# A change to a kernel

A Trainium2 kernel in raw Bass. Each change is traced through the code before it is run; then its result is given, and at the end why.

## The inputs

From the reference program:

~~~python
kernel_name = 'mk_xattn_ffn_d4_seqx_r8_913e8e'
~~~

The reference program's inputs, by name, type and shape:

~~~text
x: float32 [8, 256, 128]
ctx_1024: float32 [8, 64, 128]
L0_xattn_Wq: float32 [128, 128]
L0_xattn_Wkv: float32 [128, 16]
L0_xattn_Wo: float32 [128, 128]
L0_ffn_norm_g: float32 [128]
L0_ffn_norm_b: float32 [128]
L0_ffn_slot_g: float32 [128]
L0_ffn_slot_b: float32 [128]
L0_ffn_scale: float32 [1]
L0_ffn_slot_embeds: float32 [16, 64, 128]
L0_ffn_Wg: float32 [16, 128, 256]
L0_ffn_bg: float32 [16, 256]
L0_ffn_Wu: float32 [16, 128, 256]
L0_ffn_bu: float32 [16, 256]
L0_ffn_Wd: float32 [16, 256, 128]
L0_ffn_bd: float32 [16, 128]
L1_xattn_w_sim: float32 [384]
L1_xattn_b_sim: float32 [1]
L1_xattn_W_qv: float32 [512, 128]
L1_xattn_b_qv: float32 [128]
L1_ffn_gate_w: float32 [64, 128]
L1_ffn_gate_bias: float32 [64]
L1_ffn_Wg: float32 [64, 88, 128]
L1_ffn_Wu: float32 [64, 88, 128]
L1_ffn_Wd: float32 [64, 128, 88]
L1_ffn_Sg: float32 [176, 128]
L1_ffn_Su: float32 [176, 128]
L1_ffn_Sd: float32 [128, 176]
L2_xattn_Wq_w: float32 [128, 128]
L2_xattn_Wq_b: float32 [128]
L2_xattn_Wk_w: float32 [128, 128]
L2_xattn_Wk_b: float32 [128]
L2_xattn_Wv_w: float32 [128, 128]
L2_xattn_Wv_b: float32 [128]
L2_ffn_router_w: float32 [8, 128]
L2_ffn_w1: float32 [128, 1536]
L2_ffn_w2: float32 [1536, 128]
L3_xattn_Wk: float32 [128, 128]
L3_xattn_Wv: float32 [128, 128]
L3_xattn_bv: float32 [128]
L3_xattn_Wq: float32 [128, 128]
L3_xattn_bq: float32 [128]
L3_xattn_Wo: float32 [128, 128]
L3_xattn_bo: float32 [128]
L3_ffn_w1: float32 [512, 128]
L3_ffn_conv_w: float32 [512, 1, 3]
L3_ffn_conv_b: float32 [512]
L3_ffn_w2: float32 [128, 512]
~~~

## The kernel

This version passes the check below. Parts that the changes do not touch are left out, as marked.

~~~python
from contextlib import ExitStack
import concourse.bass as bass
from concourse import mybir
ALU = mybir.AluOpType
ACT = mybir.ActivationFunctionType
AX = mybir.AxisListType
F32 = mybir.dt.float32
BF16 = mybir.dt.bfloat16
F32R = mybir.dt.float32r
P = 128
B, N, D = 8, 256, 128
C = 64
T = B * N
NT = T // P
TB = N // P
NG = NT // 4
H0, HD = 16, D // 16
E0, S0, F0 = 16, 64, 256
ES = E0 * S0
# ... lines 20 to 26 left out
E2 = 8
# ... lines 28 to 31 left out
EPS = 1e-5
MAGIC = 1.5 * 2.0 ** 23
# ... lines 34 to 39 left out
STEPS0 = 2 * E0
def build_program(nc, A, out):
    with ExitStack() as ctx:
# ... lines 43 to 46 left out
        psum = ctx.enter_context(nc.psum_tensor("psum", [P, 8, 512], F32))
        X = sb("X", [P, NT, D])
        xn = sb("xn", [P, NT, D])
        xnT = sb("xnT", [P, T])
# ... lines 51 to 58 left out
        mv = sb("mv", [P, NT, 2])
        veps = sb("veps", [P, NT])
# ... lines 61 to 73 left out
        w1f = seT[:, 0:HID3]
        w2f = seT[:, HID3:2 * HID3].rearrange("p (c o) -> p c o", c=NC3)
        slot_gs = sb("slot_gs", [P, 2])
        ebias = sb("ebias", [P, E0, 5])
# ... lines 78 to 86 left out
        rw2 = sb("rw2", [P, E2])
# ... lines 88 to 126 left out
        def bank(k):
            return psum[:, k, :]
# ... lines 129 to 148 left out
        slotsT = carve(E0, B, S0)
# ... lines 150 to 221 left out
        pr2 = carve(NT, E2)
        best2 = carve(NT, 8)
        rest2 = carve(NT, E2)
        cw2 = carve(NT, E2)
        rs2 = carve(2, NT)
        cpk = carve(NT, 3 * E2, dt=BF16)
        cT = carve(T, dt=BF16)
# ... lines 229 to 247 left out
        w2q = carve(NC3, D, dt=BF16)
        convB = carve(4, HID3)
        taken[0] = 20000
        w3f = carve(3, HID3)
# ... lines 252 to 267 left out
        w2_in = sem("w2_in")
# ... lines 269 to 272 left out
        xh_hi = sem("xh_hi")
        xh_lo = sem("xh_lo")
# ... lines 275 to 282 left out
        x_done = sem("x_done")
        ln_var = sem("ln_var")
        ln_rstd = sem("ln_rstd")
        ln_xn = sem("ln_xn")
# ... lines 287 to 351 left out
        rl_mm = sem("rl_mm")
        rl_sig = sem("rl_sig")
        rw_done = sem("rw_done")
        rw_tp = sem("rw_tp")
        rw_sb = sem("rw_sb")
# ... lines 357 to 383 left out
        wq_done = sem("wq_done")
# ... lines 385 to 391 left out
        w3_made = sem("w3_made")
# ... lines 393 to 412 left out
        def norm_half(q, half):
            return xall[:, half, 512 * q:512 * q + 512]
# ... lines 415 to 443 left out
        REST = ["wqv", "gw1", "sgT", "suT", "sdT", "wq2", "wk2", "wv2", "rw2", "wq3", "wk3", "wv3", "wo3", "w1f", "w2f"]
        @block.sync
        def _(sp):
# ... lines 447 to 464 left out
            for dst, name in ((wqv, "wqv"), (gw1, "gw1"), (sgT, "sgT"), (suT, "suT"), (sdT, "sdT"), (wq2, "wq2"), (wk2, "wk2"),
                              (wv2, "wv2"), (rw2, "rw2"), (wq3, "wq3"), (wk3, "wk3"), (wv3, "wv3"), (wo3, "wo3")):
# ... lines 467 to 478 left out
            sp.dma_start(w1f, A["w1f"]).then_inc(w_rest, 16)
            sp.dma_start(w2f, A["w2f"]).then_inc(w_rest, 16)
            with sp.Fori(1, E0 // 2 - 1) as i:
# ... lines 482 to 485 left out
            load_edn(E0 - 1, 1, STEPS0 - 4)
            sp.wait_ge(x_done, 2 * NT)
# ... lines 488 to 498 left out
            sp.dma_start(w2all, A["w2"]).then_inc(w2_in, 16)
# ... lines 500 to 505 left out
            sp.wait_ge(x_done, 4 * NT)
            sp.wait_ge(w2_in, 16)
            sp.dma_start(convB, A["conv"].partition_broadcast(P)).then_inc(w2_in, 16)
            ot = out.rearrange("(t p) d -> p t d", p=P)
            for g in range(NG):
                sp.wait_ge(x_done, 7 * NT + 4 * g + 4)
# ... lines 512 to 514 left out
        def _(pool):
            step = [0]
            def then(ins):
                step[0] += 1
                ins.then_inc(pool_step, 1)
                pool.wait_ge(pool_step, step[0])
            pool.memset(neghalf[:, :], -0.5)
            pool.memset(epst[:, :], EPS)
# ... lines 523 to 525 left out
            pool.affine_select(out=ident[:, :], in_=ident[:, :], compare_op=ALU.not_equal, fill=1.0, base=0,
# ... lines 527 to 530 left out
                                    pattern=[[-HD, H0]], channel_multiplier=1))
            then(pool.affine_select(out=headmask[:, :], in_=headmask[:, :], compare_op=ALU.is_ge, fill=0.0, base=HD - 1,
                                    pattern=[[HD, H0]], channel_multiplier=-1))
            then(pool.tensor_tensor(rowmask[:, :], headmask[:, 0:H0 // 2], headmask[:, H0 // 2:H0], ALU.add))
            pool.memset(vstrip, 0.0)
            then(pool.memset(ostrip, 0.0))
            for par in range(2):
                for r in range(2):
                    at = 16 * par + HD * r
                    last = pool.memset(ostrip[C * r:C * r + C, par, at:at + HD], 1.0)
            last.then_inc(consts, 1)
            pool.wait_ge(consts, 2)
            pool.tensor_copy(identb[:, :], ident[:, :])
# ... lines 544 to 549 stand in the diff
                    if g >= 1 and not applied_behind(L, g - 1):
                        pool.wait_ge(ln_xn, NG * L + g)
                    if L == 1:
                        pool.wait_ge(ln_tp, g + 1)
                    then(pool.tensor_tensor(xn[:, s, :], X[:, s, :], wide(mv[:, s, 0:1], 4, D), ALU.subtract))
                    pool.tensor_tensor(xn[:, s, :], xn[:, s, :], wide(rstd[:, s].unsqueeze(2), 4, D), ALU.mult).then_inc(ln_xn, 1)
            def gate_up0_low(n, k, f):
                pool.wait_ge(wgu_hi, n + 1)
                pool.tensor_tensor(wgu_pair(f, 1), egu_part(k, f), wgu_pair(f, 0).bitcast(F32), ALU.subtract).then_inc(wgu_lo, 1)
            def experts0_low():
                gate_up0_low(0, 0, 0)
                def shifted(b, j):
                    if j == 0:
                        pool.wait_ge(row_sb, b + 1)
                    part = logit_part(b, 2 * j, 2)
                    pool.tensor_tensor(part, part, wide(shift_row(b).unsqueeze(1), 2, N), ALU.subtract).then_inc(pt_shifted, 1)
# ... lines 566 to 575 left out
                with pool.Fori(2, E0 // 2 - 1) as i:
                    expert_pair(i)
                expert_pair(E0 // 2 - 1, True)
                for j in range(4):
                    shifted(B - 1, j)
            def gate_up1_low(c, slot):
                pool.wait_ge(wgu_hi, c + 1 + STEPS0)
                pool.tensor_tensor(wgu[:, slot, 1, :], w1gu(slot), wgu[:, slot, 0, :].bitcast(F32), ALU.subtract).then_inc(wgu_lo, 1)
            def down1_low(c, slot):
                pool.wait_ge(wdn_hi, c + 1)
                pool.tensor_tensor(wdn[:, slot, 1, :], w1dn(slot), wdn[:, slot, 0, :].bitcast(F32), ALU.subtract).then_inc(wdn_lo, 1)
            def hidden1_low(n, s):
                pool.wait_ge(hh_hi, n + 1)
                pool.tensor_tensor(hh[:, s % 4, 1, :], h1[:, s % 2, :], hh[:, s % 4, 0, :].bitcast(F32), ALU.subtract).then_inc(hh_lo, 1)
            def experts1_low():
                gate_up1_low(0, 0)
                down1_low(0, 0)
                for m in range(2 * NG):
                    pool.wait_ge(sil_s, m + 1)
                    pool.tensor_tensor(uS[0:I1, m, :], uS[0:I1, m, :], silS[0:I1, m, :], ALU.mult).then_inc(hs_done, 1)
                for q in range(NG):
                    r = slice(4 * q, 4 * q + 4)
                    pool.wait_ge(rw_done, q + 1)
                    pool.tensor_copy(rw[:, r, 1, :], rw[:, r, 0, :]).then_inc(rw_twice, 1)
                for g in range(NG):
                    pool.wait_ge(sd_sb, g + 1)
                    r = slice(4 * g, 4 * g + 4)
                    pool.tensor_tensor(X[:, r, :], X[:, r, :], oT[:, 512 * g:512 * g + 512].rearrange("p (t d) -> p t d", t=4), ALU.add)
# ... lines 604 to 610 left out
                            hidden1_low(j * (4 * RG) + (s - 1), s - 1)
                        if s % 4 == 3 and weights:
                            down1_low(j * RG + ahead, ahead % 2)
                chunk_group(0)
                with pool.Fori(1, NC1 // RG - 1) as j:
                    chunk_group(j)
                chunk_group(NC1 // RG - 1, True)
                hidden1_low(UNITS1 - 1, UNITS1 - 1)
            def hidden2_low(n):
                pool.wait_ge(hh_hi, DONE1 + n + 1)
                pool.tensor_tensor(hh[:, n % 4, 1, :], h2[:, n % 2, :], hh[:, n % 4, 0, :].bitcast(F32), ALU.subtract).then_inc(hh_lo, 1)
            def w2_low(part):
# ... lines 623 to 628 stand in the diff
            def quantised_norm():
                def scaled(g):
                    s = slice(4 * g, 4 * g + 4)
                    pool.wait_ge(qi_done, 2 * g + 1)
                    pool.tensor_tensor(qa[:, s, :], xn[:, s, :], wide(qs3[:, s].unsqueeze(2), 4, D), ALU.mult).then_inc(ln_rstd, 1)
# ... lines 634 to 639 stand in the diff
                        scaled(0)
                    pool.tensor_tensor(xn[:, s, :], xn[:, s, :], wide(rstd[:, s].unsqueeze(2), 4, D), ALU.mult).then_inc(ln_xn, 1)
                    if g >= 2:
                        scaled(g - 1)
                scaled(NG - 1)
            for L in range(LAYERS):
                if L == 7:
                    pool.wait_ge(x_done, NT * 6)
                    edges = xpad[:, :, :].rearrange("p h (b n) -> p h b n", b=B)
                    pool.memset(edges[:, :, :, 0:1].bitcast(F32), 0.0)
                    pool.memset(edges[:, :, :, N + 1:N + 2].bitcast(F32), 0.0)
                    pool.memset(share.bitcast(F32), 1.0 / 32.0).then_inc(pool_made, 1)
                    quantised_norm()
                    continue
                if L == 0:
                    def keys(b):
                        pool.tensor_tensor(kbd[:, b], wide(krep[:, b * C:(b + 1) * C].unsqueeze(1), H0 // 2, C),
                                           wide(rowmask[:, :].unsqueeze(2), H0 // 2, C), ALU.mult).then_inc(kbd_done[1], 1)
# ... lines 658 to 669 left out
                    then(pool.tensor_tensor(slot_n, slot_raw, wide(smv[:, :, 0:1], ES // P, D), ALU.subtract))
                    pool.tensor_tensor(slot_n, slot_n, wide(srstd[:, 1, :].unsqueeze(2), ES // P, D), ALU.mult).then_inc(se_n, 1)
# ... lines 672 to 675 left out
                if L == 1:
                    for k in range(4 * B):
                        pool.wait_ge(brec_done, k + 1)
                        pool.tensor_tensor(qb[:, k % 4], qb[:, k % 4], wide(recB[:, k % 4].unsqueeze(2), 2, N), ALU.mult)\
# ... lines 680 to 683 left out
                    pool.wait_ge(xh_lo, E0)
                    pool.memset(eo[:, :, :, D:D + 1], 1.0).then_inc(pool_made, 1)
                if L == 2:
                    then(pool.memset(sel1, 0.0))
                    per_expert = sel1.rearrange("p a (e i) -> p (a e) i", i=8)
                    then(pool.affine_select(out=per_expert, in_=per_expert, compare_op=ALU.not_equal, fill=1.0, base=0,
                                            pattern=[[-1, E1], [0, 8]], channel_multiplier=1))
                    pool.affine_select(out=per_expert, in_=per_expert, compare_op=ALU.not_equal, fill=1.0, base=-E1,
                                       pattern=[[-1, E1], [0, 8]], channel_multiplier=1).then_inc(pool_made, 1)
                    pool.wait_ge(bt_norm, 1)
                    pool.tensor_tensor(X[:, :, :], X[:, :, :], wide(rows[:, ROW["qv1_b"], :].unsqueeze(1), NT, D), ALU.add)\
                        .then_inc(xbias_done, 1)
                if L == 3:
                    experts1_low()
                if L == 4:
                    pool.wait_ge(x_done, NT * L)
                    then(pool.memset(sel2, 0.0))
                    per_expert = sel2.rearrange("p g (e i) -> p (g e) i", i=P // 4)
                    for part in range(3):
                        last = pool.affine_select(out=per_expert, in_=per_expert, compare_op=ALU.not_equal, fill=1.0, base=-E2 * part,
                                                  pattern=[[-1, E2], [0, P // 4]], channel_multiplier=1)
                        if part < 2:
                            then(last)
# ... lines 707 to 714 stand in the diff
                        pool.wait_ge(w3_hi, k + 1)
                        pool.tensor_tensor(hh[:, k, 1, :], w3f[:, k, :], hh[:, k, 0, :].bitcast(F32), ALU.subtract).then_inc(w3_lo, 1)
        @block.scalar
        def _(act):
            def copy(dst, src):
                return act.activation(dst, src, ACT.Copy)
            def load_table(func):
                act.activation(unused[:, :], epst[:, 0:1], func)
            def ln_evac_group(L, g):
                act.wait_ge(ln_tp, NG * L + g + 1)
                dst = xnT[:, 512 * g:512 * g + 512]
                if L == 1:
# ... lines 727 to 736 left out
            def token_rows(g):
                act.wait_ge(ln_tp, g + 1)
                copy(xnT[:, 512 * g:512 * g + 512], bank(4)).then_inc(ln_xnT, 1)
# ... lines 740 to 850 left out
            with act.Fori(2, E0 // 2 - 1) as i:
                expert_pair(i)
            expert_pair(E0 // 2 - 1, True)
            load_table(ACT.Exp)
            eo_evac(E0 - 2, 0, E0 // 2 - 1)
            eo_evac(E0 - 1, 1)
            combine_exp(0)
            eo_low(E0 // 2 - 2)
            eo_low(E0 // 2 - 1)
# ... lines 860 to 890 left out
            for g in range(NG):
                r = slice(512 * g, 512 * g + 512)
                act.wait_ge(ln_tp, NG * 3 + g + 1)
                copy(xnT[:, r], bank(LN_BANKS[3][g])).then_inc(ln_xnT, 1)
                copy(norm_half(g, 0), bank(LN_BANKS[3][g])).then_inc(xh_hi, 1)
            act.wait_ge(x_done, 3 * NT)
            for hf in range(2):
                act.wait_ge(rl_mm, hf + 1)
                act.activation(sc1[:, 8 * hf:8 * hf + 8, :], bank(hf).rearrange("p (t e) -> p t e", e=E1), ACT.Sigmoid).then_inc(rl_sig, 1)
# ... lines 900 to 919 left out
            gate_up1_high(0, 0, 8 * E0 + 16)
            down1_high(0, 0, 8 * E0 + 16)
# ... lines 922 to 932 left out
            for q in range(NG):
                act.wait_ge(rw_tp, q + 1)
# ... lines 935 to 938 left out
            def chunk_group1(j, last=False):
                for s in range(4 * RG):
# ... lines 941 to 946 left out
                    if s % 4 == 0 and weights:
                        gate_up1_high(j * RG + ahead, ahead % 2, j * (8 * RG) + (8 * E0 + 16 * (ahead // 2) + 16))
                    if s % 4 == 2 and weights:
                        down1_high(j * RG + ahead, ahead % 2, j * (8 * RG) + (8 * E0 + 16 * (ahead // 2) + 16))
# ... lines 951 to 964 left out
            def w2_high(part):
                c = slice(NC2 // 4 * part, NC2 // 4 * (part + 1))
# ... lines 967 to 975 left out
            act.wait_ge(w2_in, 16)
# ... lines 977 to 993 left out
            load_table(ACT.Sigmoid)
            act.wait_ge(qk2_mm, 4)
            act.activation(v3T.rearrange("p b (r j) -> p b r j", r=2), twice(bank(5)), ACT.Identity,
                           bias=cols[:, COL["v3_b"]:COL["v3_b"] + 1]).then_inc(qk2_sb, 1)
            act.wait_ge(qk2_mm, 5)
            copy(kq3, bank(4)).then_inc(qk2_sb, 1)
            for hf in range(2):
                act.wait_ge(v2_mm, 3 + hf)
                copy(vo3[:, B // 2 * hf:B // 2 * (hf + 1), :].rearrange("p b d -> p (b d)"), bank(5 - hf)).then_inc(v2_sb, 1)
            load_table(ACT.Sigmoid)
            for g in range(NG):
                r = slice(512 * g, 512 * g + 512)
# ... lines 1006 to 1022 stand in the diff
            for n in range(UNITS2 - 1):
                hidden2_high(n)
            for q in range(NG):
                if q == 1:
                    hidden2_high(UNITS2 - 1)
                act.wait_ge(down_done, DONE1 + UNITS2 - NG + q + 1)
                copy(o2T[:, 512 * q:512 * q + 512], bank(4 + q)).then_inc(o2_sb, 1)
            act.wait_ge(w3_made, 1)
            for k in range(3):
                copy(hh[:, k, 0, :], w3f[:, k, :]).then_inc(w3_hi, 1)
            copy(cbias, convB[0:C, 3, :]).then_inc(w3_hi, 1)
            load_table(ACT.Exp)
# ... lines 1035 to 1083 left out
        def _(dve):
            step = [0]
            def then(ins):
                step[0] += 1
                ins.then_inc(dve_step, 1)
                dve.wait_ge(dve_step, step[0])
            def ln_stats(L, g):
                ts = range(4 * g, 4 * g + 4)
                if L == 0:
                    dve.wait_ge(x_in[g], 16)
                if L > 0:
                    dve.wait_ge(x_done, NT * (L - 1) + 4 * g + 4)
                for t in ts:
                    last = dve.bn_stats(stats[:, t, :], X[:, t, :])
# ... lines 1098 to 1103 stand in the diff
                    dve.tensor_scalar(veps[:, s], mv[:, s, 1], 1.0 + EPS, EPS * EPS, ALU.mult, ALU.add).then_inc(ln_var, 1)
                else:
                    dve.tensor_scalar(veps[:, s], mv[:, s, 1], EPS, None, ALU.add).then_inc(ln_var, 1)
            def ln_apply(L, g):
                dve.wait_ge(ln_rstd, NG * L + g + 1)
                if g >= 1 and applied_behind(L, g - 1):
                    dve.wait_ge(ln_xn, NG * L + g)
                for t in range(4 * g, 4 * g + 4):
                    last = dve.tensor_scalar(xn[:, t, :], X[:, t, :], mv[:, t, 0:1], rstd[:, t:t + 1], ALU.subtract, ALU.mult)
                last.then_inc(ln_xn, 1)
            def norm_behind(L, t):
                if L == 7 and t == NT - 1:
# ... lines 1116 to 1128 left out
                if t == NT - 1 and L == 3:
                    norm_low(3, 0)
                    norm_low(3, 1)
                if t == NT - 1 and L != 1:
                    ln_apply(L, NG - 1)
            def norm_low(L, g):
                dve.wait_ge(xh_hi, E0 + NG * (L // 2 - 1) + g + 1)
                dve.tensor_tensor(norm_half(g, 1), bank(LN_BANKS[L][g]), norm_half(g, 0).bitcast(F32), ALU.subtract).then_inc(xh_lo, 1)
            def output_groups(L, base):
                for g in range(NG):
                    r = slice(4 * g, 4 * g + 4)
                    dve.wait_ge(ffn_tp, base + g + 1)
                    dve.tensor_tensor(X[:, r, :], bank(g).rearrange("p (t d) -> p t d", t=4), X[:, r, :], ALU.add).then_inc(x_done, 4)
# ... lines 1142 to 1144 left out
            def token_scales(g):
                r = slice(4 * g, 4 * g + 4)
                dve.wait_ge(ln_xn, NG * 7 + g + 1)
                then(dve.tensor_reduce(am3[:, r], xn[:, r, :], AX.X, ALU.max, apply_absolute_value=True))
                then(dve.tensor_scalar(am3[:, r], am3[:, r], 1e-5, None, ALU.max))
                dve.tensor_scalar(rs3[:, r], am3[:, r], 1.0 / 127.0, None, ALU.mult)
                then(dve.reciprocal(qs3[:, r], am3[:, r]))
                dve.tensor_scalar(qs3[:, r], qs3[:, r], 127.0, None, ALU.mult).then_inc(qi_done, 1)
            def token_integers(g):
                r = slice(4 * g, 4 * g + 4)
                dve.wait_ge(ln_rstd, NG * 7 + g + 1)
                then(dve.tensor_scalar(qa[:, r, :], qa[:, r, :], MAGIC, MAGIC + 127.0, ALU.add, ALU.min))
                dve.tensor_scalar(qa[:, r, :], qa[:, r, :], MAGIC - 128.0, MAGIC, ALU.max, ALU.subtract).then_inc(qi_done, 1)
            def token_low(g):
                dve.wait_ge(xq_hi, g + 1)
                dve.tensor_tensor(padded(1, g), bank(2 + g % 2).rearrange("p (b n) -> p b n", b=2), padded(0, g).bitcast(F32), ALU.subtract)\
                    .then_inc(xq_lo, 1)
            def slot_stats():
# ... lines 1163 to 1169 left out
                dve.tensor_scalar(srstd[:, 0, :], smv[:, :, 1], EPS, None, ALU.add).then_inc(se_var, 1)
                dve.tensor_scalar(slot_gs[:, :], cols[:, COL["slot_g"]:COL["slot_g"] + 2], scal[:, 0:1], None, ALU.mult).then_inc(se_n, 1)
# ... lines 1172 to 1175 left out
            dve.tensor_tensor(kbd[:, 0], wide(krep[:, 0:C].unsqueeze(1), H0 // 2, C),
                              wide(rowmask[:, :].unsqueeze(2), H0 // 2, C), ALU.mult).then_inc(kbd_done[0], 1)
            ln_stats(0, 1)
            def bmax(k):
# ... lines 1180 to 1182 left out
                for c in range(2):
                    last = dve.tensor_tensor_reduce(
                        out=logit_part(k // 4, 2 * (k % 4) + c, 1).rearrange("p a n -> p (a n)"), in0=psum[:, k % 3, N * c:N * c + N],
                        in1=wide(zero[:, :], N), scale=-1.0, scalar=3.0e38, op0=ALU.add, op1=ALU.min,
                        accum_out=nmB[:, k % 4, c:c + 1])
                last.then_inc(bmax_done, 1)
            for t in range(NT + 3):
                if t < NT:
# ... lines 1191 to 1195 left out
                    dve.tensor_tensor(simS[:, t % 2], sim, wide(mx0[:, t % 2, :].unsqueeze(2), H0, C), ALU.subtract).then_inc(sim_used, 1)
# ... lines 1197 to 1200 left out
                if 2 <= t <= NT + 1:
# ... lines 1202 to 1204 left out
                    dve.tensor_tensor(y0T[:, u % 2, :], psum[:, 6, 0:P], rden0, ALU.mult).then_inc(y_ready, 1)
                if t >= 3:
                    u = t - 3
                    dve.wait_ge(out_ready, u + 1)
                    dve.tensor_tensor(X[:, u, :], X[:, u, :], psum[:, 7, 0:D], ALU.add).then_inc(x_done, 1)
# ... lines 1210 to 1234 left out
            def slot_halves(e, k):
# ... lines 1236 to 1238 left out
                r = slice(512 * k, 512 * k + 512)
                dve.tensor_copy(xall[:, 0, r], slots_e).then_inc(xh_hi, 1)
                dve.wait_ge(xh_hi, e + 1)
                dve.tensor_tensor(xall[:, 1, r], slots_e, xall[:, 0, r].bitcast(F32), ALU.subtract).then_inc(xh_lo, 1)
            def hidden0(n, e, f):
# ... lines 1244 to 1247 left out
                dve.scalar_tensor_tensor(h0[:, f, :], bank(2 + f), ebias[:, bass.ds(e, 1), 2 + f:3 + f].rearrange("p a b -> p (a b)"),
                                         gel[:, f, :], ALU.add, ALU.mult).then_inc(h0_done, 1)
# ... lines 1250 to 1280 left out
            with dve.Fori(2, E0 // 2 - 1) as i:
                expert_pair(i)
            expert_pair(E0 // 2 - 1, True)
            eo_high(E0 // 2 - 2)
            eo_high(E0 // 2 - 1)
            both = (w1f[:, :], w2f[:, :, :].rearrange("p c o -> p (c o)"))
            def weight_sums():
                dve.wait_ge(w_rest, 16 * (len(REST) + 1))
                for k in range(2):
                    last = dve.tensor_reduce(wsum[:, k:k + 1], both[k], AX.X, ALU.add, apply_absolute_value=True)
                last.then_inc(wsum_done, 1)
            def weight_scales():
                dve.wait_ge(wsum_mm, 1)
                then(dve.tensor_scalar(wm, psum[:, 1, 0:2], 1.0 / (D * HID3), 1e-5, ALU.mult, ALU.max))
                dve.reciprocal(wr, wm).then_inc(wq_done, 1)
            def integer_weights(part):
                k = part % 2
                if part < 2:
                    dve.wait_ge(wq_done, 1)
                    dve.tensor_scalar(both[k], both[k], wr[:, k:k + 1], MAGIC, ALU.mult, ALU.add).then_inc(wq_done, 1)
                elif part < 4:
                    dve.wait_ge(wq_done, k + 2)
                    dve.tensor_scalar(both[k], both[k], MAGIC + 1.0, MAGIC - 1.0, ALU.min, ALU.max).then_inc(wq_done, 1)
# ... lines 1304 to 1316 stand in the diff
                dve.wait_ge(comb_ready, t + 1)
                then(dve.reciprocal(rinvA[:, t:t + 1], psum[:, 2 + t % 4, D:D + 1]))
                dve.scalar_tensor_tensor(X[:, t, :], psum[:, 2 + t % 4, 0:D], rinvA[:, t:t + 1], X[:, t, :], ALU.mult, ALU.add)\
                    .then_inc(x_done, 1)
                norm_behind(2, t)
                if t == 1:
                    dve.wait_ge(w_rest, 16 * (len(REST) + 1))
                    dve.tensor_scalar(cw, ctxT[:, :], cols[:, COL["w_sim3"]:COL["w_sim3"] + 1], cols[:, COL["w_sim1"]:COL["w_sim1"] + 1],
                                      ALU.mult, ALU.add).then_inc(cw_done, 1)
                if t == 11:
                    weight_scales()
            for hf in range(2):
                r = slice(8 * hf, 8 * hf + 8)
# ... lines 1330 to 1334 left out
                dve.tensor_tensor(s1[:, r, :], sim, wide(mx1[:, r].unsqueeze(2), 8, C), ALU.subtract).then_inc(sim_sub, 1)
            for hf in range(2):
                r = slice(8 * hf, 8 * hf + 8)
                dve.wait_ge(sim_exp, hf + 1)
                then(dve.tensor_reduce(den1[:, r], e1[:, r, :], AX.X, ALU.add))
                then(dve.reciprocal(rden1[:, r], den1[:, r]))
                dve.tensor_tensor(e1n[:, r, :], e1[:, r, :], wide(rden1[:, r].unsqueeze(2), 8, C), ALU.mult).then_inc(e1_norm, 1)
# ... lines 1342 to 1346 left out
            dve.tensor_scalar(btn[0:B, :], bt[0:B, :], bsm[0:B, 2:3], None, ALU.mult).then_inc(bt_norm, 1)
            for g in range(NG):
                dve.wait_ge(hq_sb, g + 1)
                dve.tensor_tensor(hq_part(xhT, g), hq_part(hqT, g), hq_part(xnT, g), ALU.mult).then_inc(xh_done, 1)
            def folded(b):
                if b == 0:
                    dve.wait_ge(hc_sb, 1)
                dve.scalar_tensor_tensor(wfold[:, b, :], wqv[:, 3, :], hcT[:, b:b + 1], wqv[:, 0, :], ALU.mult, ALU.add).then_inc(wfold_done, 1)
# ... lines 1355 to 1357 left out
            for t in range(NT):
                dve.wait_ge(qv_ready, t + 1)
                dve.tensor_tensor(X[:, t, :], psum[:, QV_BANKS[t % 4], 0:D], X[:, t, :], ALU.add).then_inc(x_done, 1)
# ... lines 1361 to 1363 left out
            def routing():
                for hf in range(2):
                    r = slice(8 * hf, 8 * hf + 8)
                    dve.wait_ge(rl_sig, hf + 1)
                    last = dve.tensor_tensor(sfc[:, r, :], sc1[:, r, :], wide(gbias[:, :].unsqueeze(1), 8, E1), ALU.add)
# ... lines 1369 to 1376 left out
                for k in (2, 1):
                    x0, x1, y = slice(at, at + k), slice(at + k, at + 2 * k), slice(at + 2 * k, at + 3 * k)
# ... lines 1379 to 1383 left out
                then(dve.tensor_tensor(gs.rearrange("p t g -> p (t g)"), hi[:, :, at], lo[:, :, at], ALU.add))
# ... lines 1385 to 1387 left out
                then(dve.memset(topg[:, :, 4:8], 3.0e38))
                for t in range(NT):
                    last = dve.match_replace(gkeep[:, t, :], topg[:, t, :], gs[:, t, :], -3.0e38)
                then(last)
                then(dve.scalar_tensor_tensor(t1.rearrange("p t (g j) -> p (t g) j", j=8),
                                              wide(gkeep.rearrange("p t g -> p (t g)").unsqueeze(2), NT * G1, 8), -3.0e38,
                                              sfc.rearrange("p t (g j) -> p (t g) j", j=8), ALU.is_equal, ALU.mult))
# ... lines 1395 to 1397 left out
                for t in range(NT):
                    last = dve.match_replace(t2[:, t, :], top8[:, t, :], t1[:, t, :], -3.0e38)
                then(last)
                then(dve.scalar_tensor_tensor(t3, t2, -3.0e38, sc1, ALU.is_equal, ALU.mult))
                then(dve.tensor_reduce(rsum1[:, 0, :], t3, AX.X, ALU.add))
                then(dve.tensor_scalar(rsum1[:, 0, :], rsum1[:, 0, :], 1e-20, 0.4, ALU.add, ALU.mult))
                then(dve.reciprocal(rsum1[:, 1, :], rsum1[:, 0, :]))
                for q in range(NG):
                    r = slice(4 * q, 4 * q + 4)
                    dve.tensor_tensor(rw[:, r, 0, :], t3[:, r, :], wide(rsum1[:, 1, r].unsqueeze(2), 4, E1), ALU.mult).then_inc(rw_done, 1)
            norm_low(3, 2)
            norm_low(3, 3)
            routing()
            for q in range(NG):
                r = slice(512 * q, 512 * q + 512)
                dve.wait_ge(rwr_hi, q + 1)
                dve.tensor_tensor(rwr[E1:P, r], psum[E1:P, 4 + q, :], rwr[E1:P, r].bitcast(F32), ALU.subtract).then_inc(rwr_lo, 1)
# ... lines 1415 to 1418 left out
            def hidden1(n, s):
                k, own = s % 2, slice(512 * (s % 4), 512 * (s % 4) + 512)
                dve.wait_ge(up_ready, n + 1)
                dve.wait_ge(nl_done, n + 1)
                dve.tensor_tensor(bank(2 + k), bank(2 + k), sil[:, k, :], ALU.mult).then_inc(prod_done, 1)
# ... lines 1424 to 1427 left out
                dve.tensor_tensor(h1[:, k, :], bank(2 + k), rwb[:, s // 4, own], ALU.mult).then_inc(hid_done, 1)
# ... lines 1429 to 1438 left out
            def softmax(n, hf):
                r = slice(8 * hf, 8 * hf + 8)
# ... lines 1441 to 1443 left out
                dve.tensor_tensor(s2[:, r, :], sim, wide(mx2[:, r].unsqueeze(2), 8, C), ALU.subtract).then_inc(sim_sub, 1)
            def denominators(n, hf):
                r = slice(8 * hf, 8 * hf + 8)
                dve.wait_ge(sim_exp, 2 * n + hf + 3)
                then(dve.tensor_reduce(den2[:, r], e2[:, r, :], AX.X, ALU.add))
                then(dve.reciprocal(rden2[:, r], den2[:, r]))
            def attended(n, L):
                softmax(n, 0)
                denominators(n, 0)
                for t in range(NT):
                    if t == 4:
                        softmax(n, 1)
                    if t == 8:
                        denominators(n, 1)
                    dve.wait_ge(av2_ready, n * NT + t + 1)
                    dve.scalar_tensor_tensor(X[:, t, :], psum[:, ATTENDED[n] + t % 4, 0:D], rden2[:, t:t + 1], X[:, t, :], ALU.mult, ALU.add)\
# ... lines 1460 to 1478 stand in the diff
            then(dve.tensor_copy(cpk[:, :, 0:E2], cw2))
            then(dve.tensor_tensor(cw2, cw2, cpk[:, :, 0:E2], ALU.subtract))
# ... lines 1481 to 1487 stand in the diff
            for k in range(2):
                dve.wait_ge(rb_sb[k], 2 * RG + 4)
            def weighted2(n):
                dve.wait_ge(up_ready, DONE1 + n + 1)
                if n >= 3:
                    dve.wait_ge(hid_done, DONE1 + n - 2)
                q = n % NG
                dve.scalar_tensor_tensor(v2w[:, n % 3, :], bank(q), 0.0, cB[:, 0 if n < 4 * NG else 1, 512 * q:512 * q + 512], ALU.max, ALU.mult)\
                    .then_inc(prod_done, 1)
            def hidden2(n):
                dve.wait_ge(prod_done, DONE1 + n + 1)
                if n >= 2:
                    dve.wait_ge(hh_hi, DONE1 + n - 1)
                    dve.wait_ge(hh_lo, DONE1 + n - 1)
                dve.scalar_tensor_tensor(h2[:, n % 2, :], bank(n % NG), 0.0, v2w[:, n % 3, :], ALU.max, ALU.mult).then_inc(hid_done, 1)
# ... lines 1503 to 1509 left out
            dve.tensor_tensor(cbias[C // 2:C], convB[C // 2:C, 3, :], cbias[C // 2:C].bitcast(F32), ALU.subtract).then_inc(cb_lo, 1)
            attended(1, 7)
            def quant_scale(q):
                r = slice(2 * q, 2 * q + 2)
# ... lines 1514 to 1517 left out
                dve.tensor_scalar(rs4[:, r], am4[:, r], wm[:, 1:2], 1.0 / 127.0, ALU.mult, ALU.mult)
                dve.tensor_scalar(qs4[:, r], qs4[:, r], 127.0, None, ALU.mult).then_inc(qs4_done, 1)
            def integers(q):
                dve.wait_ge(ga_done, q + 1)
                then(dve.tensor_scalar(ga[:, q % 2], ga[:, q % 2], MAGIC, MAGIC + 127.0, ALU.add, ALU.min))
                if q >= 2:
                    dve.wait_ge(gi_tp, q - 1)
                dve.tensor_scalar(gi[:, q % 2].rearrange("p c n -> p (c n)"), ga[:, q % 2].rearrange("p t n -> p (t n)"),
                                  MAGIC - 128.0, MAGIC, ALU.max, ALU.subtract).then_inc(gi_done, 1)
            def outputs3(q):
                dve.wait_ge(l2_ready, q + 1)
                for k in range(2):
                    t = 2 * q + k
                    dve.scalar_tensor_tensor(X[:, t, :], psum[:, 7, P * k:P * k + P], rs4[:, t:t + 1], X[:, t, :], ALU.mult, ALU.add)\
                        .then_inc(x_done, 1)
# ... lines 1533 to 1546 left out
        def _(pe):
            def mm(dst, lhsT, rhs, start=True, stop=True):
                return pe.matmul(dst, lhsT=lhsT, rhs=rhs, start=start, stop=stop)
# ... lines 1550 to 1553 left out
            def busy(k, n):
                for _ in range(n):
                    mm(psum[:, k, 0:P], ident[:, :], ident[:, :])
            def ln_transpose(L, g):
                if L == 6:
                    busy(4, 7 if g == 1 else 3 if g else 15)
                pe.wait_ge(ln_xn, NG * L + g + 1)
# ... lines 1561 to 1567 left out
                if L == 3 and g == 2:
                    pe.wait_ge(x_done, 2 * NT + NT)
                if L == 3 and g == 3:
                    pe.wait_ge(ln_xnT, NG * L + 1)
                    pe.wait_ge(xh_lo, 1 + E0)
# ... lines 1573 to 1578 left out
            def token_rows(g):
                pe.wait_ge(ln_xn, g + 1)
# ... lines 1581 to 1583 left out
            def queries(g):
                pe.wait_ge(ln_xnT, g + 1)
                mm(bank(4), wq0[:, :], xnT[:, 512 * g:512 * g + 512]).then_inc(q_mm, 1)
            def similarities(t):
# ... lines 1588 to 1592 left out
                for r in range(2):
                    own = slice(C * r, C * r + C)
# ... lines 1595 to 1600 left out
            def values(u):
# ... lines 1602 to 1607 left out
                for k, w in enumerate((vstrip[:, b], ostrip)):
                    for par in range(2):
                        for j in range(4):
                            own, at = slice(32 * j, 32 * j + 32), P * (2 * j + par)
                            last = mm(psum[own, 6, P * k:P * k + P], w[:, par, :], simET[:, u % 2, at:at + P], par == 0, par == 1)
                last.then_inc(av_ready, 1)
            def outputs0(u):
# ... lines 1615 to 1617 left out
                if u >= 1:
                    pe.wait_ge(x_done, u)
                mm(psum[:, 7, 0:D], y0T[:, u % 2, :], wo0[:, :]).then_inc(out_ready, 1)
            def logits_slots(k):
# ... lines 1622 to 1625 left out
                for c in range(2):
                    ch = 2 * j + c
                    last = mm(psum[:, k % 3, N * c:N * c + N], seT[:, P * ch:P * ch + P], xnT[:, N * b:N * b + N])
# ... lines 1629 to 1696 left out
            def slots_part(b, hf, a):
                if a == 0:
# ... lines 1699 to 1701 left out
                    else:
                        pe.wait_ge(x_done, NT)
# ... lines 1704 to 1719 left out
            def gate_up0(n, k, f):
                slots_e = slice(512 * k, 512 * k + 512)
# ... lines 1722 to 1747 left out
            def outputs_T(c):
                pe.wait_ge(eo_sb, c * 2 + 2)
                if not isinstance(c, int) or c < E0 // 2 - 1:
# ... lines 1751 to 1757 left out
            def expert_pair(i):
                for k in range(2):
                    pe.wait_ge(xh_lo, i * 2 + (k + 1))
# ... lines 1761 to 1774 left out
            with pe.Fori(2, E0 // 2) as i:
                expert_pair(i)
            down0(STEPS0 - 2, 1, 0, 8 * E0, E0 - 2)
            down0(STEPS0 - 1, 1, 1, 8 * E0)
            outputs_T(E0 // 2 - 1)
            def sim_rows(q):
# ... lines 1781 to 1784 left out
                if q == 1:
                    pe.wait_ge(wq_done, 1)
                for r in range(2):
                    last = mm(psum[C * r:C * r + C, q % 2, 0:N], cw[:, P * q + C * r:P * q + C * r + C],
                              xnT[:, 512 * q + N * r:512 * q + N * r + N])
                last.then_inc(simT_mm, 1)
            pe.wait_ge(pool_made, 1)
            for t in range(NT):
                b = t // TB
                pe.wait_ge(eo_tok[b // 4], E0 // 2)
                pe.wait_ge(pt_sb, t + 1)
                if t >= 4:
                    pe.wait_ge(x_done, NT + t - 3)
# ... lines 1798 to 1823 left out
            pe.wait_ge(x_done, NT + 14)
# ... lines 1825 to 1827 left out
            busy(6, 9)
# ... lines 1829 to 1832 left out
            busy(6, 9)
# ... lines 1834 to 1837 left out
            for u in range(NT // 2):
                if u % 4 == 0:
                    busy(6, 3)
# ... lines 1841 to 1849 left out
            def attended(b):
                q, r = b // 2, b % 2
                pe.wait_ge(aT_sb, q // 2 + 1)
                own = slice(C * r, C * r + C)
# ... lines 1854 to 1864 left out
            def features(t):
# ... lines 1866 to 1868 left out
                if t >= 4:
                    pe.wait_ge(x_done, 2 * NT + t - 3)
# ... lines 1871 to 1874 left out
            for t in range(NT):
# ... lines 1876 to 1878 left out
                mm(psum[:, QV_BANKS[t % 4], 0:D], xnT[:, P * t:P * t + P], wfold[:, t // TB, :], False, True).then_inc(qv_ready, 1)
            for g in range(NG + 1):
                if g < NG:
                    ln_transpose(3, g)
                if g >= 1:
                    pe.wait_ge(ln_xnT, 3 * NG + g)
                    for t in range(4 * g - 4, 4 * g):
                        last = mm(psum[:, t // 8, E1 * (t % 8):E1 * (t % 8) + E1], xnT[:, P * t:P * t + P], gw1[:, :])
                    if g % 2 == 0:
                        last.then_inc(rl_mm, 1)
            pe.wait_ge(x_done, 3 * NT)
            def shared_gate_up(m):
# ... lines 1891 to 1893 left out
                mm(psum[0:I1, 3 + c, :], sgT[:, I1 * c:I1 * c + I1], xnT[:, 512 * g:512 * g + 512])
                mm(psum[0:I1, 5 + c, :], suT[:, I1 * c:I1 * c + I1], xnT[:, 512 * g:512 * g + 512]).then_inc(sg_ready, 1)
            def gate_up1(n, s, slot):
# ... lines 1897 to 1899 left out
                product(bank(k), lambda h: wgu[:, slot, h, 0:P], lambda h: norm_half(q, h)).then_inc(gate_ready, 1)
                if later(n, 2):
                    pe.wait_ge(hid_done, n - 1)
                product(bank(2 + k), lambda h: wgu[:, slot, h, P:2 * P], lambda h: norm_half(q, h)).then_inc(up_ready, 1)
# ... lines 1904 to 1917 left out
            def routing_rows():
                pe.wait_ge(sd_sb, NG)
                for q in range(NG):
# ... lines 1921 to 1923 left out
                    last.then_inc(rw_tp, 1)
# ... lines 1925 to 1946 left out
            for m in range(2 * NG):
                if m == 0:
                    pe.wait_ge(xh_lo, NG + E0)
# ... lines 1950 to 1952 left out
            pe.wait_ge(rl_sig, 2)
# ... lines 1954 to 1972 left out
            def scores(n, L, hf, kq):
                for t in range(8 * hf, 8 * hf + 8):
                    pe.wait_ge(ln_xnT, NG * L + t // 4 + 1)
                    b, at = t // TB, C * (t % 8)
                    last = mm(psum[:, SCORES[n] + hf, at:at + C], xnT[:, P * t:P * t + P], kq[:, C * b:C * b + C], False, t % 8 == 7)
# ... lines 1978 to 1994 left out
            def attend(n, L, t, vals):
                b, own = t // TB, slice(C * (t % TB), C * (t % TB) + C)
# ... lines 1997 to 1999 left out
                if t >= 4:
                    pe.wait_ge(x_done, L * NT + t - 3)
                mm(psum[:, ATTENDED[n] + t % 4, 0:D], e2T[own, P * b:P * b + P], vals[own, b, :]).then_inc(av2_ready, 1)
            mm(bank(4), wk2[:, :], ctxT[:, :]).then_inc(qk2_mm, 1)
            busy(7, 3)
# ... lines 2005 to 2026 left out
            pairs_T(0, 1)
            mm(bank(5), wv3[:, :], ctxT[:, :]).then_inc(qk2_mm, 1)
            for t in range(8, NT):
                attend(0, 4, t, v2)
                if t == 11:
                    pe.wait_ge(qk2_sb, 3)
                    mm(bank(4), wq3[:, :], k3T).then_inc(qk2_mm, 1)
            for hf in range(2):
                pe.wait_ge(qk2_sb, 4 + hf)
                values(hf, 5 - hf, None, "o3_b")
            for g in range(NG + 1):
                if g < NG:
# ... lines 2039 to 2048 stand in the diff
                if n in (0, UNITS2 // 2):
                    pe.wait_ge(wgu_lo, STEPS0 + NC1 + 1 + n // (UNITS2 // 2))
                if n >= 4:
                    pe.wait_ge(hid_done, DONE1 + n - 3)
# ... lines 2053 to 2060 stand in the diff
                pe.wait_ge(hh_hi, DONE1 + n + 1)
                mm(bank(4 + q), w2part(1, c, 1), hh[:, n % 4, 0, :], c == 0, False)
                mm(bank(4 + q), w2part(0, c, 1), hh[:, n % 4, 0, :], False, False)
                pe.wait_ge(hh_lo, DONE1 + n + 1)
                mm(bank(4 + q), w2part(0, c, 1), hh[:, n % 4, 1, :], False, c == NC2 - 1).then_inc(down_done, 1)
            def combine_rows2():
                pe.wait_ge(rw_done, NG + 1)
                for q in range(2):
                    half = bank(4 + q).bitcast(BF16)
                    for j in range(8):
                        last = pe.transpose(half[0:3 * E2, P * j:P * j + P], cpk[:, 8 * q + j, :], identb[:, :])
                    last.then_inc(rw_tp, 1)
                busy(6, 6)
                pe.wait_ge(pool_made, 3)
                pe.wait_ge(rw_sb, 2)
                for k in range(2 * NG):
# ... lines 2077 to 2079 left out
                    mm(bank(4 + q), sel2[0:3 * E2, e, :], cT[0:3 * E2, 512 * q:512 * q + 512]).then_inc(rb_mm, 1)
                for q in range(2):
                    pe.wait_ge(rb_sb[q], 2 * RG + 4)
                busy(7, 12)
# ... lines 2084 to 2144 left out
            def output3(q):
                pe.wait_ge(gi_sb, q + 1)
                if q:
                    pe.wait_ge(x_done, 7 * NT + 2 * q)
                for k in range(2):
                    for c in range(NC3):
                        last = mm(psum[:, 7, P * k:P * k + P], giT[:, q % 2, NC3 * k + c, :], w2q[:, c, :], c == 0, c == NC3 - 1)
                last.then_inc(l2_ready, 1)
            busy(0, 4)
            tokens_T(0)
            busy(0, 5)
# ... lines 2156 to 2158 left out
            for turn in range(PAIRS + 2):
                if turn == 1:
                    pe.wait_ge(x_done, 7 * NT)
# ... lines 2162 to 2171 left out
def kernel(**inputs):
# ... lines 2173 to 2186 left out
    edn = v["L0_ffn_Wd"].reshape(E0, 2, P, D).transpose(0, 2, 1, 3).reshape(E0, P, 2 * D)
# ... lines 2188 to 2197 left out
    laid = {
# ... lines 2199 to 2225 left out
        "rw2": v["L2_ffn_router_w"].T,
# ... lines 2227 to 2230 left out
        "w1f": v["L3_ffn_w1"].T,
        "w2f": v["L3_ffn_w2"].T.reshape(NC3, P, D).transpose(1, 0, 2),
# ... lines 2233 to 2243 left out
~~~

## The check

Each version is built for the chip and then run in the instruction-level simulator with its race detector on. The run must end, and the outputs must be finite and agree with the reference within bounds. A version can fail by a data race, a semaphore race, a deadlock, NaN or inf, wrong values, a read of memory that it has not written, or a refusal by the build. The simulator fills memory that was never written with NaN and refuses most reads of bytes that still belong to an earlier tile.

## Change 1, to the kernel above

~~~diff
--- before.py
+++ after.py
@@ -544,6 +544,8 @@
             def ln_power(L, g):
                 s = slice(4 * g, 4 * g + 4)
                 pool.wait_ge(ln_var, NG * L + g + 1)
+                if L == 5:
+                    then(pool.tensor_scalar(veps[:, s], mv[:, s, 1], EPS, None, ALU.add))
                 pool.tensor_tensor(rstd[:, s], veps[:, s], neghalf[:, s], ALU.pow).then_inc(ln_rstd, 1)
                 if applied_behind(L, g):
                     pool.wait_ge(ln_rstd, NG * L + g + 1)
@@ -623,6 +625,14 @@
                 c = slice(NC2 // 2 * part, NC2 // 2 * (part + 1))
                 pool.wait_ge(wgu_hi, STEPS0 + NC1 + 1 + part)
                 pool.tensor_tensor(w2r[:, 1, c], w2all[:, c], w2r[:, 0, c].bitcast(F32), ALU.subtract).then_inc(wgu_lo, 1)
+            def layer3_weights():
+                both = (w1f, w2f.rearrange("p c o -> p (c o)"))
+                pool.wait_ge(w2_in, 32)
+                pool.wait_ge(wq_done, 6)
+                for k in range(3):
+                    last = pool.tensor_tensor(w3f[:, k, :], both[0], convB[:, k, :], ALU.mult)
+                last.then_inc(w3_made, 1)
+                pool.tensor_scalar(w2q.rearrange("p c o -> p (c o)"), both[1], MAGIC, None, ALU.subtract)
             def experts2_low():
                 for n in range(UNITS2):
                     hidden2_low(n)
@@ -634,6 +644,7 @@
                 for g in range(NG):
                     s = slice(4 * g, 4 * g + 4)
                     pool.wait_ge(ln_var, NG * 7 + g + 1)
+                    then(pool.tensor_scalar(veps[:, s], mv[:, s, 1], EPS, None, ALU.add))
                     then(pool.tensor_tensor(rstd[:, s], veps[:, s], neghalf[:, s], ALU.pow))
                     then(pool.tensor_tensor(xn[:, s, :], X[:, s, :], wide(mv[:, s, 0:1], 4, D), ALU.subtract))
                     if g == 1:
@@ -707,8 +718,14 @@
                     last.then_inc(pool_made, 1)
                     w2_low(0)
                 if L == 5:
+                    pool.wait_ge(ln_xn, NG * 5 + NG)
+                    for g in range(NG):
+                        r = slice(512 * g, 512 * g + 512)
+                        pool.wait_ge(xh_hi, E0 + NG + g + 1)
+                        pool.tensor_tensor(norm_half(g, 1), xnT[:, r], norm_half(g, 0).bitcast(F32), ALU.subtract).then_inc(xh_lo, 1)
                     pool.wait_ge(rw_done, NG + 1)
                     w2_low(1)
+                    layer3_weights()
                     experts2_low()
                 if L == 6:
                     for k in range(3):
@@ -1006,17 +1023,17 @@
                 act.wait_ge(ln_tp, NG * 5 + g + 1)
                 copy(xnT[:, r], bank(LN_BANKS[5][g])).then_inc(ln_xnT, 1)
                 copy(norm_half(g, 0), bank(LN_BANKS[5][g])).then_inc(xh_hi, 1)
-            act.wait_ge(x_done, 5 * NT)
-            act.wait_ge(rl_mm, 3)
-            act.activation(pr2, psum[:, 0, 256:256 + NT * E2].rearrange("p (t e) -> p t e", e=E2), ACT.Sigmoid).then_inc(rl_sig, 1)
+                if g >= 2:
+                    act.wait_ge(rl_mm, g + 1)
+                    act.activation(pr2[:, 8 * (g - 2):8 * (g - 2) + 8, :], psum[:, g - 2, 256:256 + 8 * E2].rearrange("p (t e) -> p t e", e=E2),
+                                   ACT.Sigmoid).then_inc(rl_sig, 1)
             def hidden2_high(n):
                 act.wait_ge(hid_done, DONE1 + n + 1)
                 if n >= 4:
                     act.wait_ge(down_done, DONE1 + n - 3)
                 copy(hh[:, n % 4, 0, :], h2[:, n % 2, :]).then_inc(hh_hi, 1)
-            for q in range(2):
-                act.wait_ge(rw_tp, NG + q + 1)
-                copy(cT[0:3 * E2, 1024 * q:1024 * q + 1024], bank(4 + q).bitcast(BF16)[0:3 * E2, :]).then_inc(rw_sb, 1)
+            act.wait_ge(rw_tp, NG + 1)
+            copy(cT[0:3 * E2, 0:1024], bank(4).bitcast(BF16)[0:3 * E2, :]).then_inc(rw_sb, 1)
             for k in range(4):
                 act.wait_ge(rb_mm, NG * RG + 2 * k + 1)
                 copy(cB[:, k // 2, 1024 * (k % 2):1024 * (k % 2) + 512], bank(4 + 2 * (k % 2))).then_inc(rb_sb[0], 1)
@@ -1098,6 +1115,9 @@
                 then(last)
                 for t in ts:
                     last = dve.bn_aggr(mv[:, t, :], stats[:, t, :])
+                if L in (5, 7):
+                    last.then_inc(ln_var, 1)
+                    return
                 then(last)
                 s = slice(4 * g, 4 * g + 4)
                 if L == 1:
@@ -1304,13 +1324,6 @@
                 elif part == 4:
                     dve.wait_ge(wq_done, 4)
                     dve.tensor_scalar(both[0], both[0], MAGIC, wm[:, 0:1], ALU.subtract, ALU.mult).then_inc(wq_done, 1)
-            def layer3_weights():
-                dve.wait_ge(w2_in, 32)
-                dve.wait_ge(wq_done, 6)
-                for k in range(3):
-                    last = dve.tensor_tensor(w3f[:, k, :], both[0], convB[:, k, :], ALU.mult)
-                last.then_inc(w3_made, 1)
-                dve.tensor_scalar(w2q.rearrange("p c o -> p (c o)"), both[1], MAGIC, None, ALU.subtract).then_inc(wq_done, 1)
             for t in range(NT):
                 if t == NT // 2:
                     weight_sums()
@@ -1460,19 +1473,21 @@
                         .then_inc(x_done, 1)
                     norm_behind(L, t)
             attended(0, 5)
-            for g in range(NG):
-                norm_low(5, g)
-            dve.wait_ge(rl_sig, 3)
-            for t in range(NT):
-                last = dve.max(best2[:, t, :], pr2[:, t, :])
-            then(last)
-            dve.tensor_tensor(rs2[:, 0, :], best2[:, :, 0], best2[:, :, 1], ALU.add)
-            then(dve.memset(best2[:, :, 2:8], 3.0e38))
+            def two_best(hf):
+                ts, r = range(8 * hf, 8 * hf + 8), slice(8 * hf, 8 * hf + 8)
+                dve.wait_ge(rl_sig, 3 + hf)
+                for t in ts:
+                    last = dve.max(best2[:, t, :], pr2[:, t, :])
+                then(last)
+                then(dve.memset(best2[:, r, 2:8], 3.0e38))
+                for t in ts:
+                    last = dve.match_replace(rest2[:, t, :], best2[:, t, :], pr2[:, t, :], -3.0e38)
+                return last
+            two_best(0)
+            then(two_best(1))
+            then(dve.tensor_tensor(rs2[:, 0, :], best2[:, :, 0], best2[:, :, 1], ALU.add))
             dve.tensor_scalar(rs2[:, 0, :], rs2[:, 0, :], 1e-20, None, ALU.add)
-            for t in range(NT):
-                last = dve.match_replace(rest2[:, t, :], best2[:, t, :], pr2[:, t, :], -3.0e38)
-            then(last)
-            dve.tensor_tensor(rest2, pr2, rest2, ALU.not_equal)
+            then(dve.tensor_tensor(rest2, pr2, rest2, ALU.not_equal))
             then(dve.reciprocal(rs2[:, 1, :], rs2[:, 0, :]))
             then(dve.tensor_tensor(cw2, rest2, pr2, ALU.mult))
             then(dve.tensor_tensor(cw2, cw2, wide(rs2[:, 1, :].unsqueeze(2), NT, E2), ALU.mult))
@@ -1481,7 +1496,8 @@
             then(dve.tensor_copy(cpk[:, :, E2:2 * E2], cw2))
             then(dve.tensor_tensor(cw2, cw2, cpk[:, :, E2:2 * E2], ALU.subtract))
             dve.tensor_copy(cpk[:, :, 2 * E2:3 * E2], cw2).then_inc(rw_done, 1)
-            layer3_weights()
+            dve.wait_ge(rw_tp, NG + 2)
+            dve.tensor_copy(cT[0:3 * E2, 1024:2048], bank(5).bitcast(BF16)[0:3 * E2, :]).then_inc(rw_sb, 1)
             for k in range(4):
                 dve.wait_ge(rb_mm, NG * RG + 2 * k + 2)
                 dve.tensor_copy(cB[:, k // 2, 1024 * (k % 2) + 512:1024 * (k % 2) + 1024], bank(5 + 2 * (k % 2))).then_inc(rb_sb[1], 1)
@@ -2039,10 +2055,11 @@
                     ln_transpose(5, g)
                 if g >= 1:
                     pe.wait_ge(ln_xnT, 5 * NG + g)
-                    pe.wait_ge(x_done, 5 * NT - 3)
+                    pe.wait_ge(x_done, 5 * NT - 3 + g // 3)
                     for t in range(4 * g - 4, 4 * g):
-                        last = mm(psum[:, 0, 256 + E2 * t:256 + E2 * t + E2], xnT[:, P * t:P * t + P], rw2[:, :])
-            last.then_inc(rl_mm, 1)
+                        last = mm(psum[:, t // 8, 256 + E2 * (t % 8):256 + E2 * (t % 8) + E2], xnT[:, P * t:P * t + P], rw2[:, :])
+                    if g % 2 == 0:
+                        last.then_inc(rl_mm, 1)
             pe.wait_ge(x_done, 5 * NT)
             def up2(n):
                 c, q = n // NG, n % NG
@@ -2053,8 +2070,8 @@
                 else:
                     pe.wait_ge(xh_lo, E0 + NG + q + 1)
                 if n == 0:
-                    busy(1, 4)
-                    pe.wait_ge(rl_sig, 3)
+                    busy(2, 4)
+                    pe.wait_ge(rl_sig, 4)
                 product(bank(q), lambda h: w2part(h, c, 0), lambda h: norm_half(q, h)).then_inc(up_ready, 1)
             def down2(n):
                 c, q = n // NG, n % NG
~~~

### Trace

1. Hunks in order.
- `ln_power`: for L==5, Pool forms `veps` from `mv` before the power.
- New Pool `layer3_weights`: reads w1f, w2f, convB; writes w3f, w2q; waits `w2_in` 32 and `wq_done` 6; increments `w3_made`, not `wq_done`.
- `quantised_norm`: Pool forms `veps`.
- Pool L==5: four `norm_half(g, 1)` from xnT with `xh_lo`, then `layer3_weights()`.
- ScalarE: sigmoid into pr2 in two halves, banks 0 and 1, inside the g loop; `x_done` 5*NT wait dropped; only cT[0:1024] copied.
- `ln_stats`: early return for L 5 and 7 with `ln_var` on `bn_aggr`.
- VectorE `layer3_weights` and the L5 `norm_low` calls removed; `two_best` by halves; cT[1024:2048] copied from bank 5.
- PE: router logits in banks 0/1, `rl_mm` twice, `busy(2, 4)`, `rl_sig` 4.

2. `ln_power`, L=5. VectorE issues four `bn_aggr`, the last with `.then_inc(ln_var, 1)`; Pool waits NG*5+g+1. The count per group stays one. `then(pool.tensor_scalar(veps[:, s], mv[:, s, 1], EPS, None, ALU.add))` waits before `pow` reads veps, so the Pool read-after-write is covered. The value equals the old else-branch, as L is not 1. Could a later mv write overtake Pool? `ln_stats(6, g)` waits `x_done` NT*5+4g+4, downstream of this norm. Could `ln_apply` read mv or rstd early? It waits `ln_rstd` first, which Pool raises after `ln_var`. L=7 works alike, with `then` on the new line.

3. PE and ScalarE router loop, NT=16, NG=4. Logits:
- g=1: waits `x_done` 80-3+0=77, t=0..3 in bank 0.
- g=2: 77, t=4..7 in bank 0, `rl_mm` becomes 3 (two came from L3).
- g=3: 78, t=8..11 in bank 1.
- g=4: 78, t=12..15 in bank 1, `rl_mm` becomes 4.
Columns run 256 to 319 of each bank. The old 77 guard for bank 0 matches attended t=12 there; t=13 in the next bank gives 78, which the new term supplies.

4. Does ScalarE deadlock with PE? At ScalarE g=2, both copies precede `act.wait_ge(rl_mm, g + 1)`, i.e. 3. PE reaches 3 with `ln_xnT` 5*NG+2, from ScalarE g=1, and its own group-2 transpose. PE g=3 needs `ln_xnT` of group 2, already issued. PE g=4 needs group 3's first copy, issued before ScalarE waits for 4. No cycle. While ScalarE reads bank 0, PE writes bank 1; bank 0 is rewritten by `up2(0)` only after `pe.wait_ge(rl_sig, 4)`.

5. Dropped `act.wait_ge(x_done, 5 * NT)`. The first pr2 half may be written at `x_done` 77, while VectorE finishes t=13..15 reading rden2 and bank data. Does carved pr2 overlay something still in use? PE's `rl_mm` follows all attend matmuls, so their e2T and vals reads are done; `den2` and e2 reads of both halves finished by t=8. Only rden2 and X remain. X is an `sb` tensor of its own; rden2's placement against pr2 is in left-out lines, so no overlap can be shown. The second half follows group 3's norm and hence all of `x_done`.

6. `busy(2, 4)` in `up2(0)`: attended bank 2 is released by `pe.wait_ge(x_done, 5 * NT)`. Bank 1 now holds logits, so the move away from it is needed. `LN_BANKS[5]` is left out; nothing printed puts a pending read in bank 2.

7. `xh_lo` from Pool. `xh_hi` before L5 is E0+NG; group g makes E0+NG+g+1, the number Pool waits for. ScalarE is strict FIFO and copied xnT before the half, so xnT is written. xnT is F32 SBUF, legal where Pool could not read the bank, and holds the same values. PE waits the same E0+NG+q+1. Does Pool come too late? It waits `ln_xn` 24, then `xh_hi`, and only afterwards `rw_done`; nothing here depends on experts2. The old L3 increments by VectorE precede through x_done, so counts cannot mix. xnT is next overwritten by a norm downstream of the experts.

8. Bank reuse for `combine_rows2`: it waits `rw_done` NG+1. VectorE no longer waits `xh_hi`, so are ScalarE's LN-bank copies finished? `two_best(1)` waits `rl_sig` 4, whose activation follows the last `copy(norm_half(g, 0), ...)`. Ordered.

9. `two_best`: half 0 waits 3, half 1 waits 4. Inside, max, memset of columns 2:8 and match_replace are separated by `then`. `then(two_best(1))` also covers half 0's earlier queue entries. The rs2 add reads columns 0 and 1, untouched by the memset. The plain `tensor_scalar` on rs2 is followed by `then(... not_equal)`, so reciprocal sees it; cw2 then has rest2 ready. Values are as before.

10. cT: `rw_tp` rises to NG+1 after bank 4 and NG+2 after bank 5. ScalarE reads bank 4 [24,1024] and VectorE bank 5, both bf16 reads into SBUF; the Trainium skill's PSUM page allows reads of any dtype on both engines. PE waits `rw_sb` 2, the total, so either order of increments needs both.

11. `layer3_weights` on Pool. `wq_done`: 1 from wr, 3 after parts 0 and 1, 5 after 2 and 3, 6 after part 4; 6 therefore orders both w1f and w2f. `w2_in` 32 covers convB. Pool needs neither PSUM nor a result of its own here. w3f and w2q could overlay cw2 or best2: Pool waits `rw_done` NG+1, whose instruction is VectorE's last use of cw2. The older VectorE version already overlapped in time with cpk and cT users. ScalarE reads w3f after `w3_made` 1.

12. VectorE lost its `w2_in` 32 wait but reads convB for cbias. That subtraction needs ScalarE's cbias copy first; ScalarE waits `w3_made`, itself behind `w2_in` 32. The connecting VectorE wait is in left-out lines.

13. The dropped seventh `wq_done`. w2q is written before `experts2_low`, so Pool's later `hh_lo` increments, waited for by `down2`, order it before `output3`. GpSimd cores process their shares in order, so a later completion on all eight covers it. Would a wait for 7 remain? The printed waits are 1, k+2, 4 and 6; the PE lines before `output3` are left out. A surviving 7 would hang, but none is printed.

14. Pool delay: `hidden2_low(0)` now follows the weight work; PE and VectorE merely wait, and no input of that work depends on hidden2.

15. No printed line shows a failure. The riskiest new access is PE reading w2q without its own semaphore, closed by Pool's later `hh_lo` and `pe.wait_ge(hh_lo, DONE1 + n + 1)`. Residual risks are a hidden `wq_done` 7 wait, first, then pr2's overlay. The forecast is a pass.

Verdict before the run: it passes the check (chance of passing: 75 in 100).

### Result

The version passed the check. It also gave the right result on a Trainium2 chip.

## Why change 1 passed

A near version failed with a data race:

~~~text
PsumBankConflict: PSUM bank conflict (core 0): Activation READ(psum) and the earlier PE WRITE(psum) both use PSUM bank 1, partitions 0-31, and nothing orders them: the earlier instruction is PE instruction #3146 and engine Activation is only synchronized with PE instructions through #3142.
Prior Instruction I-7759 :  PE Matmult out=[dt.float32@psum_set+512:[[4096, 128], [1, 128]]] in=[dt.float32@ident_set:[[128, 128], [1, 128]], dt.float32@ident_set:[[128, 128], [1, 128]]] start_tensor_calc=True stop_tensor_calc=True tile_size=(128, 128) tile_position=(0, 0) 
[cut]
~~~

From that version to this one:

~~~diff
--- before.py
+++ after.py
@@ -2071,5 +2071,5 @@
                     pe.wait_ge(xh_lo, E0 + NG + q + 1)
                 if n == 0:
-                    busy(1, 4)
+                    busy(2, 4)
                     pe.wait_ge(rl_sig, 4)
                 product(bank(q), lambda h: w2part(h, c, 0), lambda h: norm_half(q, h)).then_inc(up_ready, 1)
~~~

The easiest place to break was the PE filler before `up2(0)`. The change puts the second half of the router logits in PSUM bank 1: `psum[:, t // 8, ...]` for t = 8 to 15. ScalarE reads that bank with `psum[:, g - 2, 256:256 + 8 * E2]` at g = 3.

The last logit matmul raises `rl_mm` to 4, and PE then goes on to the filler before `pe.wait_ge(rl_sig, 4)`. Nothing makes the filler wait for that sigmoid, so its bank must be one that the sigmoid does not read. `busy(2, 4)` gives that: the sigmoids read banks 0 and 1 only. The products into `bank(q)` come after `rl_sig` 4.

The near version kept `busy(1, 4)`. The message shows a PE write at `psum_set+512`, the start of bank 1, 128 columns wide, from `ident_set`: this is `busy`. The Activation read is synchronized with PE through #3142, and the write is #3146, four later. So #3142 is likely the last logit matmul, #3146 the fourth filler, and the reader likely the second sigmoid.

The columns are disjoint (0 to 127 against 256 to 319). The message's rule is bank and partitions, and the Trainium skill's PSUM page likewise guards by bank and quadrant. Before the change the sigmoid read bank 0 alone, which kept `busy(1, 4)` safe.

The trace in hindsight. The forecast was right. Step 6 decided it by noting that bank 1 "now holds logits", but it did not name the pair: ScalarE's second sigmoid read against an unordered PE filler write. Step 15 then ranked w2q as the riskiest access instead.

Steps 3, 5, 6, 12 and 13 rested on left-out lines: carve addresses, `LN_BANKS` and `ATTENDED` values, the cbias wait, and PE lines before `output3`. Step 7's F32 type for xnT was also assumed.

The result settles, for the simulator, that no leftover `wq_done` 7 wait hangs and that no pr2 overlay is flagged. The separate chip run gave the right result.

To carry over. When a change spreads matmul results over a further PSUM bank, check filler matmuls issued after the increment that the reader waits for and before the reader's semaphore is waited for: where nothing else orders them against the reader, they must use a bank (or at least a quadrant) that the reader does not touch, even where the columns differ.
